# A change to a kernel

A Trainium2 kernel in Tile for eight cores. Each change is traced through the code before it is run; then its result is given, and at the end why.

## The inputs

From the reference program:

~~~python
kernel_name = 'mk_recurrent_d2_jaxref_r8_69b37c'
~~~

The reference program's inputs, by name, type and shape, before any split over the cores:

~~~text
L0_attn_x: bfloat16 [8, 512, 128]
L0_attn_Wq: bfloat16 [128, 128]
L0_attn_bq: bfloat16 [128]
L0_attn_Wk: bfloat16 [128, 128]
L0_attn_bk: bfloat16 [128]
L0_attn_Wv: bfloat16 [128, 128]
L0_attn_bv: bfloat16 [128]
L0_ffn_gate: bfloat16 [128, 8]
L0_ffn_W1: bfloat16 [8, 128, 256]
L0_ffn_b1: bfloat16 [8, 256]
L0_ffn_W2: bfloat16 [8, 256, 128]
L0_ffn_b2: bfloat16 [8, 128]
L1_attn_norm_w: bfloat16 [128]
L1_attn_in_proj_w: bfloat16 [512, 128]
L1_attn_conv_w: bfloat16 [256, 4]
L1_attn_conv_b: bfloat16 [256]
L1_attn_x_proj_w: bfloat16 [40, 256]
L1_attn_dt_proj_w: bfloat16 [256, 8]
L1_attn_dt_proj_b: bfloat16 [256]
L1_attn_A_log: bfloat16 [256, 16]
L1_attn_D: bfloat16 [256]
L1_attn_out_proj_w: bfloat16 [128, 256]
L1_ffn_centroids: bfloat16 [8, 128]
L1_ffn_gamma: bfloat16 [8, 128]
L1_ffn_beta: bfloat16 [8, 128]
L1_ffn_W1: bfloat16 [8, 512, 128]
L1_ffn_b1: bfloat16 [8, 512]
L1_ffn_W2: bfloat16 [8, 128, 512]
L1_ffn_b2: bfloat16 [8, 128]
~~~

## The kernel

This version passes the check below.

~~~python
import concourse.bass as bass
from concourse import mybir
from concourse.masks import make_identity
from contextlib import ExitStack
F32 = mybir.dt.float32
BF = mybir.dt.bfloat16
HF = mybir.dt.float16
AF = mybir.ActivationFunctionType
OP = mybir.AluOpType
AX = mybir.AxisListType
EPS = 1e-5
NEG = -1.0e30
T, D, TB = 512, 128, 4
E0, H0 = 8, 256
E1, F1 = 8, 512
DI, NS = 256, 16
def input_shard_spec():
    return {"L0_attn_x": (("core_a", "core_b", "hbm"), None, None)}
def kernel(tc, ins, outs):
    nc = tc.nc
    V, S, G, PE, SP = nc.vector, nc.scalar, nc.gpsimd, nc.tensor, nc.sync
    out = outs[0]
    with ExitStack() as ctx:
        cst = ctx.enter_context(tc.tile_pool(name="cst", bufs=1))
        wk = ctx.enter_context(tc.tile_pool(name="wk", bufs=1))
        rot = ctx.enter_context(tc.tile_pool(name="rot", bufs=4))
        pp = ctx.enter_context(tc.tile_pool(name="pp", bufs=1, space=bass.MemoryType.PSUM))
        flip, solo = [0], [False]
        def ps(name, tag=None, shape=(128, 512), dt=F32):
            if tag is None:
                flip[0] += 1
                tag = "pa" if solo[0] or flip[0] % 2 else "pb"
            bufs = {"pa": 3, "pb": 3, "acc": 2}[tag]
            return pp.tile(list(shape), dt, name=name, tag=tag, bufs=bufs)
        def sb(shape, dt, name, tag=None):
            return wk.tile(shape, dt, name=name, tag=tag or name)
        def con(shape, dt, name):
            return cst.tile(shape, dt, name=name)
        def mm(o, a, b, start=True, stop=True):
            PE.matmul(o, lhsT=a, rhs=b, start=start, stop=stop, skip_group_check=True)
        ctx.enter_context(tc.manual_schedule())
        S.preload_act_table_set("exp_and_others")
        wrm = con([128, T], BF, "wrm")
        V.memset(wrm[:], 0.0)
        def zpad(n, name, eng=V):
            t = con([128, n], BF, name)
            eng.memset(t[:], 0.0)
            return t
        vecs = zpad(128, "vecs")
        b20 = zpad(128, "b20")
        bvr = zpad(128, "bvr")
        idb = con([128, 128], BF, "idb")
        make_identity(nc, idb[:])
        cgb = zpad(128, "cgb")
        xpn = zpad(DI, "xpn")
        cbr = zpad(DI, "cbr")
        b11 = zpad(F1, "b11")
        b21 = zpad(128, "b21")
        nhalf = con([128, 4], F32, "nhalf")
        V.memset(nhalf[:], -0.5)
        xb = sb([128, TB, D], BF, "xb")
        gateb, wq, wkk, wv = con([128, E0], BF, "gateb"), con([128, 128], BF, "wq"), con([128, 128], BF, "wkk"), con([128, 128], BF, "wv")
        bqc = con([128, 1], BF, "bqc")
        w10 = con([128, E0, H0], BF, "w10")
        w20 = con([128, E0, 2, 128], BF, "w20")
        winp = con([128, 4, 128], BF, "winp")
        cwb = con([128, 2, 4], BF, "cwb")
        wout = con([128, DI], BF, "wout")
        dtp = con([128, 2, 8], BF, "dtp")
        alog = con([128, 2, NS], BF, "alog")
        w11t = con([128, 1, E1 * F1], BF, "w11t")
        w21t = con([128, 4, E1 * 128], BF, "w21t")
        SP.dma_start(out=xb[:].rearrange("p (h q) d -> p h (q d)", h=2), in_=ins["L0_attn_x"][0, :, :].rearrange("(h p q) d -> p h (q d)", h=2, q=2))
        S.dma_start(out=gateb[:], in_=ins["L0_ffn_gate"][:, :])
        SP.dma_start(out=wkk[:], in_=ins["L0_attn_Wk"][:, :])
        S.dma_start(out=wq[:], in_=ins["L0_attn_Wq"][:, :])
        S.dma_start(out=bqc[:], in_=ins["L0_attn_bq"][:].rearrange("(h o) -> h o", o=1))
        S.dma_start(out=wv[:], in_=ins["L0_attn_Wv"][:, :])
        G.dma_start(out=vecs[0:16, :], in_=ins["L0_ffn_b1"][:, :].rearrange("e (j h) -> (e j) h", h=128))
        G.dma_start(out=vecs[16:17, :], in_=ins["L1_attn_norm_w"][:].rearrange("(o h) -> o h", o=1))
        G.dma_start(out=vecs[17:19, :], in_=ins["L1_attn_dt_proj_b"][:].rearrange("(o h) -> o h", o=2))
        G.dma_start(out=vecs[19:21, :], in_=ins["L1_attn_D"][:].rearrange("(o h) -> o h", o=2))
        for q in range(2):
            SP.dma_start(out=w10[:, q * 4:q * 4 + 4, :], in_=ins["L0_ffn_W1"][q * 4:q * 4 + 4, :, :].rearrange("e d h -> d e h"))
        ones = con([128, T], BF, "ones")
        V.memset(ones[:], 1.0)
        SP.dma_start(out=bvr[0:1, :], in_=ins["L0_attn_bv"][:].rearrange("(o h) -> o h", o=1))
        SP.dma_start(out=cwb[:], in_=ins["L1_attn_conv_w"][:, :].rearrange("(i e) k -> e i k", e=128))
        SP.dma_start(out=cgb[0:8, :], in_=ins["L1_ffn_centroids"][:, :])
        SP.dma_start(out=cgb[8:16, :], in_=ins["L1_ffn_gamma"][:, :])
        SP.dma_start(out=cgb[16:24, :], in_=ins["L1_ffn_beta"][:, :])
        SP.dma_start(out=xpn[0:40, :], in_=ins["L1_attn_x_proj_w"][:, :])
        SP.dma_start(out=winp[:], in_=ins["L1_attn_in_proj_w"][:, :].rearrange("(i e) d -> e i d", e=128))
        SP.dma_start(out=dtp[:], in_=ins["L1_attn_dt_proj_w"][:, :].rearrange("(i e) k -> e i k", e=128))
        SP.dma_start(out=b20[0:8, :], in_=ins["L0_ffn_b2"][:, :])
        for q in range(2):
            SP.dma_start(out=w20[:, q * 4:q * 4 + 4, :, :], in_=ins["L0_ffn_W2"][q * 4:q * 4 + 4, :, :].rearrange("e (j h) d -> h e j d", h=128))
        SP.dma_start(out=wout[:], in_=ins["L1_attn_out_proj_w"][:, :])
        SP.dma_start(out=alog[:], in_=ins["L1_attn_A_log"][:, :].rearrange("(i e) k -> e i k", e=128))
        SP.dma_start(out=cbr[0:1, :], in_=ins["L1_attn_conv_b"][:].rearrange("(o h) -> o h", o=1))
        SP.dma_start(out=b11[0:8, :], in_=ins["L1_ffn_b1"][:, :])
        SP.dma_start(out=b21[0:8, :], in_=ins["L1_ffn_b2"][:, :])
        SP.dma_start_transpose(out=w11t[:], in_=ins["L1_ffn_W1"][:, :, :].rearrange("e f d -> (e f) d"))
        SP.dma_start_transpose(out=w21t[:], in_=ins["L1_ffn_W2"][:, :, :].rearrange("e d f -> (e d) f"))
        idh = con([128, 128], HF, "idh")
        G.tensor_copy(idh[:], idb[:])
        def warm(n, N=512):
            p = ps("pwarm", "pa" if solo[0] else "acc")
            for _ in range(n):
                mm(p[:, 0:N], wrm[:, 0:128], wrm[:, 0:N])
        warm(5)
        def stats(dst, src, nm, tbs):
            st = sb([128, len(tbs), 6], F32, nm + "st%d" % tbs[0])
            for k, t in enumerate(tbs):
                V.bn_stats(st[:, k, :], src[:, t, :])
            for k, t in enumerate(tbs):
                V.bn_aggr(dst[:, t, :], st[:, k, :])
        mv0 = sb([128, TB, 2], F32, "mv0")
        stats(mv0, xb, "l0", range(TB))
        r0 = sb([128, TB], F32, "r0")
        ve0 = sb([128, TB], F32, "ve0")
        V.tensor_scalar(ve0[:], mv0[:, :, 1], EPS, None, op0=OP.add)
        G.tensor_tensor(r0[:], ve0[:], nhalf[:], op=OP.pow)
        negi = con([128, 128], BF, "negi")
        G.tensor_scalar(negi[:], idb[:], NEG, 1.0, op0=OP.mult, op1=OP.mult)
        id2 = con([128, 128, 2], HF, "id2")
        G.tensor_copy(id2[:], idb[:].unsqueeze(2).to_broadcast([128, 128, 2]))
        pxr = ps("pxr")
        for t in range(TB):
            mm(pxr[:, t * 128:(t + 1) * 128], xb[:, t, :], idb[:])
        warm(3, 256)
        xtr = sb([128, T], BF, "xtr")
        S.copy(xtr[:], pxr[:])
        xn = sb([128, TB, D], HF, "xn")
        for t in range(TB):
            V.tensor_scalar(xn[:, t, :], xb[:, t, :], mv0[:, t, 0:1], r0[:, t:t + 1], op0=OP.subtract, op1=OP.mult)
        plg = ps("plg")
        for t in range(TB):
            mm(plg[:, t * 8:t * 8 + 8], xtr[:, t * 128:(t + 1) * 128], gateb[:])
        mm(plg[:, 32:40], ones[:, 0:128], gateb[:])
        pm = ps("pm")
        mm(pm[:, 0:128], wq[:], wkk[:])
        mm(pm[:, 128:129], wkk[:], bqc[:])
        mqk = con([128, 128], HF, "mqk")
        S.mul(mqk[:], pm[:, 0:128], 1.0 / 128)
        ccol = con([128, 1], F32, "ccol")
        S.mul(ccol[:], pm[:, 128:129], 1.0 / 128)
        warm(4, 256)
        pxt = ps("pxt")
        for t in range(TB):
            mm(pxt[:, t * 128:(t + 1) * 128], xn[:, t, :], idh[:])
        xnt = sb([128, T], HF, "xnt")
        S.copy(xnt[:, 0:256], pxt[:, 0:256])
        V.tensor_copy(xnt[:, 256:512], pxt[:, 256:512])
        pm2 = ps("pm2")
        mm(pm2[:, 256:384], wv[:], idb[:])
        mm(pm2[:, 384:512], vecs[:], idb[:])
        vcol = con([128, 24], F32, "vcol")
        V.tensor_copy(vcol[:], pm2[:, 384:408])
        wvt = con([128, 128], HF, "wvt")
        S.copy(wvt[:], pm2[:, 256:384])
        def b3(a):
            return a.unsqueeze(2).to_broadcast([128, TB, 8])
        def gating():
            lg = sb([128, TB, 8], F32, "lg")
            V.tensor_tensor(lg[:], plg[:, 32:40].unsqueeze(1).to_broadcast([128, TB, 8]), b3(mv0[:, :, 0]), op=OP.mult)
            V.tensor_tensor(lg[:], plg[:, 0:32].rearrange("p (t e) -> p t e", e=8), lg[:], op=OP.subtract)
            m1 = sb([128, TB], F32, "m1")
            V.tensor_reduce(m1[:], lg[:], axis=AX.X, op=OP.max)
            dl = sb([128, TB, 8], F32, "dl")
            V.tensor_tensor(dl[:], lg[:], b3(m1[:]), op=OP.subtract)
            V.tensor_tensor(dl[:], dl[:], b3(r0[:]), op=OP.mult)
            ex0 = sb([128, TB, 8], F32, "ex0")
            S.activation(ex0[:], dl[:], AF.Exp)
            eq = sb([128, TB, 8], F32, "eq")
            V.tensor_scalar(eq[:], dl[:], 0.0, NEG, op0=OP.is_ge, op1=OP.mult)
            V.tensor_tensor(eq[:], eq[:], dl[:], op=OP.add)
            m2 = sb([128, TB], F32, "m2")
            V.tensor_reduce(m2[:], eq[:], axis=AX.X, op=OP.max)
            mk = sb([128, TB, 8], F32, "mk")
            V.tensor_tensor(mk[:], dl[:], b3(m2[:]), op=OP.is_ge)
            yield
            V.tensor_tensor(mk[:], mk[:], ex0[:], op=OP.mult)
            ssum = sb([128, TB], F32, "ssum")
            V.tensor_reduce(ssum[:], mk[:], axis=AX.X, op=OP.add)
            zsum = sb([128, TB], F32, "zsum")
            V.tensor_reduce(zsum[:], ex0[:], axis=AX.X, op=OP.add)
            V.scalar_tensor_tensor(ssum[:], zsum[:], 1e-12, ssum[:], op0=OP.mult, op1=OP.max)
            V.reciprocal(ssum[:], ssum[:])
            V.tensor_tensor(wgt[:], mk[:], b3(ssum[:]), op=OP.mult)
            V.tensor_copy(wgp[:, :, 0:8], wgt[:])
            yield
        wgt = sb([128, TB, 8], F32, "wgt")
        wgp = sb([128, TB, 128], HF, "wgp")
        G.memset(wgp[:], 0.0)
        ohp = sb([128, TB, 128], HF, "ohp")
        amp = sb([128, TB, 128], HF, "amp")
        G.memset(ohp[:], 0.0)
        G.memset(amp[:], 0.0)
        cdg = con([128, 2, 4, 128], BF, "cdg")
        cw32 = con([128, 2, 4], F32, "cw32")
        G.tensor_copy(cw32[:], cwb[:])
        for i in range(2):
            for k in range(4):
                G.tensor_scalar(cdg[:, i, k, :], idb[:], cw32[:, i, k:k + 1], 1.0, op0=OP.mult, op1=OP.mult)
        ddg = con([128, 2, 128], HF, "ddg")
        for i in range(2):
            G.tensor_scalar(ddg[:, i, :], idb[:], vcol[:, 19 + i:20 + i], 0.5, op0=OP.mult, op1=OP.mult)
        cvw = con([128, 2, 4, 128], HF, "cvw")
        zw, wot = con([128, 2, 128], HF, "zw"), con([128, 2, 128], HF, "wot")
        xpt = con([128, 2, 128], HF, "xpt")
        dtpt = con([128, DI], BF, "dtpt")
        cgt = con([128, 24], F32, "cgt")
        centh = con([128, 8], BF, "centh")
        wdt = con([128, 2, DI], HF, "wdt")
        dtpp = con([128, 2, 128], BF, "dtpp")
        G.memset(dtpp[:], 0.0)
        G.tensor_copy(dtpp[:, :, 0:8], dtp[:])
        xpz = con([128, DI], BF, "xpz")
        G.memset(xpz[:], 0.0)
        G.tensor_copy(xpz[0:8, :], xpn[0:8, :])
        G.memset(xpt[:], 0.0)
        def prep1():
            for i in range(2):
                p = ps("pcw")
                mm(p[:], winp[:, i, :], cdg[:, i, :, :].rearrange("p k d -> p (k d)"))
                V.tensor_scalar(cvw[:, i, :, :].rearrange("p k d -> p (k d)"), p[:], vcol[:, 16:17], None, op0=OP.mult)
        def prep2():
            p = ps("pzw")
            for i in range(2):
                mm(p[:, i * 128:(i + 1) * 128], winp[:, 2 + i, :], idb[:])
                mm(p[:, 256 + i * 128:384 + i * 128], wout[:, i * 128:(i + 1) * 128], idb[:])
            S.mul(zw[:].rearrange("p i d -> p (i d)"), p[:, 0:256], vcol[:, 16:17])
            S.mul(wot[:].rearrange("p i d -> p (i d)"), p[:, 256:512], 0.5)
            p = ps("pxp")
            for i in range(2):
                mm(p[:, i * 128:(i + 1) * 128], xpn[:, i * 128:(i + 1) * 128], idb[:])
                mm(p[:, 256 + i * 128:384 + i * 128], dtpp[:, i, :], idb[:])
            S.copy(dtpt[:], p[:, 256:512])
            S.mul(xpt[:, :, 0:40], p[:, 0:256].rearrange("p (i d) -> p i d", d=128)[:, :, 0:40], 0.5)
        def prep3():
            p = ps("pwd")
            for i in range(2):
                mm(p[:, i * 256:(i + 1) * 256], xpz[:, i * 128:(i + 1) * 128], dtpt[:])
            S.mul(wdt[:].rearrange("p i d -> p (i d)"), p[:], 0.5)
        def prep0():
            p = ps("pcg")
            mm(p[:, 0:128], cgb[:], idb[:])
            V.tensor_copy(cgt[:], p[:, 0:24])
        nega = con([128, 2, NS], F32, "nega")
        a0 = sb([128, E0, 2, T], HF, "a0", "big")
        l1n = [0]
        DV = (6, 8, 9, 11, 12, 14)
        def l1(n, dve=()):
            for _ in range(n):
                k = l1n[0]
                l1n[0] += 1
                e, j = k // 2, k % 2
                p = ps("pu0")
                mm(p[:], w10[:, e, j * 128:(j + 1) * 128], xnt[:])
                bcol = vcol[:, k:k + 1]
                if k in dve:
                    V.tensor_scalar(a0[:, e, j, :], p[:], bcol, 0.0, op0=OP.add, op1=OP.max)
                else:
                    S.activation(a0[:, e, j, :], p[:], AF.Relu, bias=bcol)
        warm(3, 256)
        pg = ps("pg")
        mm(pg[:], mqk[:], xnt[:])
        gT = sb([128, T], HF, "gT")
        S.activation(gT[:], pg[:], AF.Identity, bias=ccol[:])
        gt = gating()
        next(gt)
        l1(2)
        nmx = sb([128, TB], BF, "nmx")
        for lb in range(TB):
            sl = slice(lb * 128, (lb + 1) * 128)
            p = ps("psc")
            mm(p[:], gT[:, sl], xnt[:], True, False)
            mm(p[:, sl], idb[:], negi[:], False, True)
            V.tensor_reduce(nmx[:, lb:lb + 1], p[:], axis=AX.X, op=OP.max, negate=True)
        pvv = ps("pvv")
        for t in range(TB):
            sl = slice(t * 128, (t + 1) * 128)
            mm(pvv[:, sl], xnt[:, sl], wvt[:], True, False)
            mm(pvv[:, sl], ones[:, 0:128], bvr[:], False, True)
        v1 = sb([128, TB, 129], HF, "v1")
        G.memset(v1[:, :, 128:129], 1.0)
        S.copy(v1[:, :, 0:128], pvv[:].rearrange("p (t d) -> p t d", d=128))
        prep0()
        G.tensor_copy(centh[:], cgt[:, 0:8])
        w11g = con([128, E1, F1], HF, "w11g")
        bet8 = con([128, E1, 128], BF, "bet8")
        G.memset(bet8[:], 0.0)
        for e in range(E1):
            G.tensor_copy(bet8[:, e, e:e + 1], cgt[:, 16 + e:17 + e])
        b1f = con([128, F1], HF, "b1f")
        for e in range(E1):
            G.tensor_scalar(w11g[:, e, :], w11t[:, 0, e * F1:(e + 1) * F1], cgt[:, 8 + e:9 + e], 1.0, op0=OP.mult, op1=OP.mult)
        l1(3)
        next(gt)
        pt = sb([128, TB, T], HF, "pt", "pt")
        for mb in range(TB):
            sl = slice(mb * 128, (mb + 1) * 128)
            p = ps("pst")
            mm(p[:], xnt[:, sl], gT[:], True, False)
            mm(p[:, sl], idb[:], negi[:], False, False)
            for lb in range(TB):
                mm(p[:, lb * 128:(lb + 1) * 128], nmx[:, lb:lb + 1].to_broadcast([128, 128]), idb[:], False, lb == TB - 1)
            S.activation(pt[:, mb, :], p[:], AF.Exp)
            l1(2, DV)
        l1(3, DV)
        pwt = ps("pwt")
        for t in range(TB):
            mm(pwt[:, t * 128:(t + 1) * 128], wgp[:, t, :], idh[:])
        wgT = sb([128, T], HF, "wgT")
        S.copy(wgT[:], pwt[:])
        rs = sb([128, TB], F32, "rs")
        att = sb([128, TB, D], F32, "att")
        def att_out(k):
            if True:
                pk = ps("patt")
                for q in range(2):
                    lb = 2 * k + q
                    for mb in range(TB):
                        mm(pk[:, q * 129:(q + 1) * 129], pt[:, mb, lb * 128:(lb + 1) * 128], v1[:, mb, :], mb == 0, mb == TB - 1)
                pv3 = pk[:, 0:258].rearrange("p (t d) -> p t d", d=129)
                V.reciprocal(rs[:, 2 * k:2 * k + 2], pv3[:, :, 128])
                for q in range(2):
                    lb = 2 * k + q
                    V.tensor_scalar(att[:, lb, :], pv3[:, q, 0:128], rs[:, lb:lb + 1], 0.5, op0=OP.mult, op1=OP.mult)
        pmoe = ps("pmoe", "acc")
        x1 = sb([128, TB, D], F32, "x1")
        mv1 = sb([128, TB, 2], F32, "mv1")
        va = sb([128, TB], F32, "va")
        rr = sb([128, TB], F32, "rr")
        hn = sb([128, TB, D], HF, "hn")
        hnt = sb([128, T + 4], HF, "hnt")
        G.memset(hnt[:, 0:4], 0.0)
        hnr = hnt[:, 4:T + 4].rearrange("p (h c q) -> p h q c", h=2, q=2)
        th0 = sb([128, T], F32, "th0")
        pend = []
        def acc_flush(keep=0):
            while len(pend) > keep:
                t, hf, yw = pend.pop(0)
                sl = slice(t * 128, (t + 1) * 128)
                for e4 in range(4):
                    mm(pmoe[:, sl], idh[:], yw[:, e4, :], False, hf == 1 and e4 == 3)
        def moe0_tb(t, hook=None):
            sl = slice(t * 128, (t + 1) * 128)
            mm(pmoe[:, sl], wgT[:, sl], b20[:], t == 0, False)
            for hf in range(2):
                p = ps("py0")
                for e4 in range(4):
                    e = hf * 4 + e4
                    for j in range(2):
                        mm(p[:, e4 * 128:(e4 + 1) * 128], a0[:, e, j, sl], w20[:, e, j, :], j == 0, j == 1)
                acc_flush(1)
                if hook is not None and hf == 1:
                    hook()
                yw = rot.tile([128, 4, 128], HF, name="yw")
                if hf == 0:
                    V.tensor_tensor(yw[:], p[:].rearrange("p (e d) -> p e d", d=128),
                                    wgt[:, t, hf * 4:hf * 4 + 4].unsqueeze(2).to_broadcast([128, 4, 128]), op=OP.mult)
                else:
                    for e4 in range(4):
                        S.mul(yw[:, e4, :], p[:, e4 * 128:(e4 + 1) * 128], wgt[:, t, 4 + e4:5 + e4])
                pend.append((t, hf, yw))
        ve1 = sb([128, TB], F32, "ve1")
        rho = sb([128, TB], F32, "rho")
        xn1 = sb([128, TB, D], HF, "xn1")
        def x1_half(k):
            cs = slice(k * 256, (k + 1) * 256)
            ts = slice(2 * k, 2 * k + 2)
            S.activation(th0[:, cs], pmoe[:, cs], AF.Tanh, scale=0.5)
            xv = x1[:, ts, :].rearrange("p t d -> p (t d)")
            V.scalar_tensor_tensor(xv, th0[:, cs], 1.0, pmoe[:, cs], op0=OP.add, op1=OP.mult)
            V.tensor_tensor(xv, xv, att[:, ts, :].rearrange("p t d -> p (t d)"), op=OP.mult)
            V.tensor_tensor(xv, xv, xb[:, ts, :].rearrange("p t d -> p (t d)"), op=OP.add)
            stats(mv1, x1, "l1", [2 * k, 2 * k + 1])
            V.tensor_scalar(va[:, ts], mv1[:, ts, 1], 1.0 + EPS, EPS * EPS, op0=OP.mult, op1=OP.add)
            G.tensor_tensor(rr[:, ts], va[:, ts], nhalf[:, ts], op=OP.pow)
        def rho_both():
            G.tensor_scalar(ve1[:], mv1[:, :, 1], EPS, 1.0, op0=OP.add, op1=OP.mult)
            G.tensor_tensor(rho[:], ve1[:], nhalf[:], op=OP.pow)
            G.tensor_tensor(rho[:], rho[:], va[:], op=OP.mult)
            G.tensor_tensor(rho[:], rho[:], rr[:], op=OP.mult)
        def xn1_all():
            for t in range(TB):
                V.tensor_scalar(xn1[:, t, :], hn[:, t, :], rho[:, t:t + 1], None, op0=OP.mult)
        def hn_half(k):
            for t in (2 * k, 2 * k + 1):
                V.tensor_scalar(hn[:, t, :], x1[:, t, :], mv1[:, t, 0:1], rr[:, t:t + 1], op0=OP.subtract, op1=OP.mult)
        pht = [None]
        def ht_half(k):
            pht[0] = ps("pht")
            for t in (2 * k, 2 * k + 1):
                mm(pht[0][:, t * 128:(t + 1) * 128], hn[:, t, :], idh[:])
            S.copy(hnr[:, k, :, :], pht[0][:, k * 256:(k + 1) * 256].rearrange("p (b c) -> p b c", b=2))
        K = 256
        x1f = x1[:].rearrange("p t d -> p (t d)")
        xi, pdt, pcb, pzz, zth, cls, R = {}, {}, {}, {}, {}, {}, {}
        zs = sb([128, 2, T], HF, "zs")
        dlt = sb([128, 2, T], F32, "dlt")
        du = sb([128, 2, T], HF, "du")
        dut = sb([128, TB, DI], HF, "dut")
        bt = sb([128, 8, TB, 2], HF, "bt")
        bd = sb([128, 8, TB, 128, 2], HF, "bd", "big")
        crep = sb([128, NS, T], HF, "crep")
        mrep = sb([128, E1, T], HF, "mrep")
        oht = sb([128, T], HF, "oht")
        mx = sb([128, TB], F32, "mx")
        al = sb([128, TB], F32, "al")
        am = sb([128, TB, 8], F32, "am")
        amT = sb([128, T], HF, "amT")
        c40 = con([128, 1], F32, "c40")
        G.memset(c40[:], 40.0)
        def hs(k):
            return slice(k * K, (k + 1) * K)
        ths = {}
        def conv(k):
            xi[k] = sb([128, 2, K], HF, "xi%d" % k)
            for i in range(2):
                p = ps("pxi", "pb")
                for c in range(4):
                    mm(p[:, 0:K], cvw[:, i, c, :], hnt[:, 1 + c + k * K:1 + c + k * K + K], c == 0, False)
                mm(p[:, 0:K], cbr[:, i * 128:(i + 1) * 128], ones[:, 0:K], False, True)
                th = rot.tile([128, K], F32, name="th")
                S.activation(th[:], p[:, 0:K], AF.Tanh, scale=0.5)
                ths[k, i] = th, p
        def xi_v(k, i):
            th, p = ths[k, i]
            V.scalar_tensor_tensor(xi[k][:, i, :], th[:], 1.0, p[:, 0:K], op0=OP.add, op1=OP.mult)
        def chain_z():
            for k in range(2):
                p = ps("pz")
                for i in range(2):
                    mm(p[:, i * K:(i + 1) * K], zw[:, i, :], hnt[:, 4 + k * K:4 + k * K + K])
                zsb = rot.tile([128, 2 * K], HF, name="zsb", bufs=2)
                zr = rot.tile([128, 2 * K], F32, name="zr", bufs=2)
                S.mul(zsb[:], p[:], 2.0)
                S.activation(zr[:], p[:], AF.Relu, bias=c40[:])
                yield
                S.activation(zr[:], zr[:], AF.Exp, scale=-1.0, bias=c40[:])
                yield
                S.activation(zr[:], zr[:], AF.Ln, bias=1.0)
                yield
                S.activation(zr[:], zr[:], AF.Exp, scale=-1.0)
                G.tensor_tensor(zs[:, :, hs(k)], zr[:].rearrange("p (i c) -> p i c", i=2), zsb[:].rearrange("p (i c) -> p i c", i=2), op=OP.mult)
                yield
        def front_b(k):
            p = ps("pdt", "acc")
            for i in range(2):
                for j in range(2):
                    mm(p[:, i * K:(i + 1) * K], wdt[:, j, i * 128:(i + 1) * 128], xi[k][:, j, :], j == 0, j == 1)
            pdt[k] = p
            p = ps("pcb")
            for i in range(2):
                mm(p[:, 0:K], xpt[:, i, :], xi[k][:, i, :], i == 0, i == 1)
            for b in range(2):
                for i in range(2):
                    mm(p[:, K + b * 16:K + b * 16 + 16], xi[k][:, i, b * 128:(b + 1) * 128], xpt[:, i, 8:24], i == 0, i == 1)
            pcb[k] = p
        def softplus_a(k, i):
            cl = rot.tile([128, K], F32, name="cl")
            V.tensor_scalar(cl[:], pdt[k][:, i * K:(i + 1) * K], vcol[:, 17 + i:18 + i], 40.0, op0=OP.add, op1=OP.min)
            cls[k, i] = cl
        def softplus_e(k, i):
            S.activation(cls[k, i][:], cls[k, i][:], AF.Exp)
        def softplus_l(k, i):
            S.activation(cls[k, i][:], cls[k, i][:], AF.Ln, bias=1.0)
        cdr = nc.dram_tensor("cdr", [2, NS, K], HF)
        mdr = nc.dram_tensor("mdr", [2, E1, K], HF)
        def c_out(k):
            csb = sb([128, K], HF, "csb%d" % k)
            (S.copy if k else V.tensor_copy)(csb[0:40, :], pcb[k][0:40, 0:K])
            SP.dma_start(out=cdr[k, :, :], in_=csb[24:40, :])
        def c_rep(k, q):
            SP.dma_start(out=crep[:, q * 8:(q + 1) * 8, hs(k)], in_=cdr[k, q * 8:(q + 1) * 8, :].partition_broadcast(128))
        def m_rep(k):
            SP.dma_start(out=mrep[:, :, hs(k)], in_=mdr[k, :, :].partition_broadcast(128))
        def b_out(k):
            V.tensor_copy(bt[:, :, 2 * k:2 * k + 2, :], pcb[k][:, K:K + 32].rearrange("p (b a c) -> p a b c", b=2, c=2))
        def mk_bd(sp, eng=V, ts=slice(0, TB), n=TB):
            eng.tensor_tensor(bd[:, sp, ts, :, :], id2[:].unsqueeze(1).to_broadcast([128, n, 128, 2]),
                              bt[:, sp, ts, :].unsqueeze(2).to_broadcast([128, n, 128, 2]), op=OP.mult)
        def bd_half(sp, k, eng=V):
            mk_bd(sp, eng, slice(2 * k, 2 * k + 2), 2)
        def delta(k, i):
            dl(k, i)
            du_(k, i)
        def dl(k, i):
            V.scalar_tensor_tensor(dlt[:, i, hs(k)], pdt[k][:, i * K:(i + 1) * K], vcol[:, 17 + i:18 + i], cls[k, i][:], op0=OP.add, op1=OP.max)
        def du_(k, i):
            V.scalar_tensor_tensor(du[:, i, hs(k)], dlt[:, i, hs(k)], 0.5, xi[k][:, i, :], op0=OP.mult, op1=OP.mult)
        def dut_t(k, i, sc=1.0):
            p = ps("pdu")
            for b in range(2):
                t = 2 * k + b
                mm(p[:, b * 128:(b + 1) * 128], du[:, i, t * 128:(t + 1) * 128], idh[:])
            S.mul(dut[:, 2 * k:2 * k + 2, i * 128:(i + 1) * 128], p[:, 0:K].rearrange("p (t d) -> p t d", d=128), sc)
        def route_a1(k):
            R["psc", k] = ps("psc1")
            for b in range(2):
                mm(R["psc", k][:, b * 8:b * 8 + 8], hnr[:, k, b, :], centh[:])
        def route_a2(k):
            ts = slice(2 * k, 2 * k + 2)
            sc = R["psc", k][:, 0:16].rearrange("p (t e) -> p t e", e=8)
            V.tensor_reduce(mx[:, ts], sc, axis=AX.X, op=OP.max)
            V.tensor_tensor(ohp[:, ts, 0:8], sc, mx[:, ts].unsqueeze(2).to_broadcast([128, 2, 8]), op=OP.is_ge)
        def route_b(k):
            p = ps("poh")
            for b in range(2):
                mm(p[:, b * 128:(b + 1) * 128], ohp[:, 2 * k + b, :], idh[:])
            V.tensor_copy(oht[:, hs(k)].rearrange("p (c b) -> p b c", b=2), p[:, 0:K].rearrange("p (b c) -> p b c", b=2))
            SP.dma_start(out=mdr[k, :, :], in_=oht[0:8, hs(k)])
        def chain_r():
            V.tensor_tensor(al[:], rho[:], mx[:], op=OP.mult)
            V.tensor_scalar(al[:], al[:], -1.0, 80.0, op0=OP.mult, op1=OP.min)
            yield
            S.activation(al[:], al[:], AF.Exp)
            yield
            yield
            V.tensor_scalar(al[:], al[:], 1.0, None, op0=OP.add)
            V.reciprocal(al[:], al[:])
            V.tensor_tensor(am[:], ohp[:, :, 0:8], b3(al[:]), op=OP.mult)
            V.tensor_copy(amp[:, :, 0:8], am[:])
            yield
            yield
            p = ps("pam")
            for t in range(TB):
                mm(p[:, t * 128:(t + 1) * 128], amp[:, t, :], idh[:])
            S.copy(amT[:], p[:])
        def chain_f():
            vb = sb([128, T], F32, "vb")
            sp1 = sb([128, T], F32, "sp1", "th0")
            for k in range(2):
                S.activation(vb[:, hs(k)], pdt[k][:, K:2 * K], AF.Identity, bias=vcol[:, 18:19])
            for _ in range(3):
                yield
            G.tensor_scalar(sp1[:], vb[:], 40.0, 1.0, op0=OP.min, op1=OP.mult)
            yield
            yield
            S.activation(sp1[:], sp1[:], AF.Exp)
            S.activation(sp1[:], sp1[:], AF.Ln, bias=1.0)
            yield
            V.tensor_tensor(dlt[:, 1, :], vb[:], sp1[:], op=OP.max)
            for k in range(2):
                G.tensor_tensor(du[:, 1, hs(k)], dlt[:, 1, hs(k)], xi[k][:, 1, :], op=OP.mult)
            yield
            yield
            dut_t(0, 1, 0.5)
            yield
            dut_t(1, 1, 0.5)
        def b1fold():
            p = ps("pb1", "pb")
            for e in range(E1):
                mm(p[:], bet8[:, e, :], w11t[:, 0, e * F1:(e + 1) * F1], e == 0, False)
                if e in (1, 5):
                    yield
            mm(p[:], idb[:], b11[:], False, True)
            R["pb1"] = p
        def chain_m():
            xm = sb([128, E1, T], HF, "xm")
            a1 = sb([128, 4, T], HF, "a1", "pt")
            def mask(k, e):
                V.tensor_tensor(xm[:, e:e + 2, hs(k)], hnt[:, 4 + k * K:4 + k * K + K].unsqueeze(1).to_broadcast([128, 2, K]),
                                mrep[:, e:e + 2, hs(k)], op=OP.mult)
            def layer1(k):
                for f2 in range(2):
                    p = ps("pu1")
                    for g in range(2):
                        f = f2 * 2 + g
                        o = p[:, g * K:(g + 1) * K]
                        for e in range(E1):
                            mm(o, w11g[:, e, f * 128:(f + 1) * 128], xm[:, e, hs(k)], e == 0, False)
                            if g * 8 + e in (5, 11):
                                yield
                        mm(o, b1f[:, f * 128:(f + 1) * 128], oht[:, hs(k)], False, True)
                    S.activation(a1[:, f2 * 2:f2 * 2 + 2, hs(k)], p[:].rearrange("p (f c) -> p f c", f=2), AF.Relu)
                    yield
            mask(0, 0)
            mask(0, 2)
            mask(0, 4)
            mask(0, 6)
            yield
            for _ in layer1(0):
                yield
            acc = ps("pffn", "acc")
            a1r = a1[:].rearrange("p f (h c q) -> p f h q c", h=2, q=2)
            pend = []
            def flush(keep):
                while len(pend) > keep:
                    t, hf, yw = pend.pop(0)
                    for e4 in range(4):
                        mm(acc[:, t * 128:(t + 1) * 128], idh[:], yw[:, e4, :], False, hf == 1 and e4 == 3)
            for t in range(TB):
                sl = slice(t * 128, (t + 1) * 128)
                if t == 2:
                    for _ in layer1(1):
                        yield
                for hf in range(2):
                    p = ps("py1")
                    for f in range(4):
                        mm(p[:], a1r[:, f, t // 2, t % 2, :], w21t[:, f, hf * 512:(hf + 1) * 512], f == 0, f == 3)
                        if f == 1:
                            flush(1)
                            yield
                    if hf == 0:
                        mm(acc[:, sl], amT[:, sl], b21[:], t == 0, False)
                        mm(acc[:, sl], idh[:], xn1[:, t, :], False, False)
                    yw = rot.tile([128, 4, 128], HF, name="yw")
                    for e4 in range(4):
                        S.mul(yw[:, e4, :], p[:, e4 * 128:(e4 + 1) * 128], am[:, t, hf * 4 + e4:hf * 4 + e4 + 1])
                    pend.append((t, hf, yw))
                    if t == 0:
                        mask(1, 4 * hf)
                        mask(1, 4 * hf + 2)
                    yield
            flush(1)
            yield
            flush(0)
            yield
            sg = sb([128, T], F32, "sg")
            S.activation(sg[:], acc[:], AF.Relu, bias=c40[:])
            S.activation(sg[:], sg[:], AF.Exp, scale=-1.0, bias=c40[:])
            yield
            S.activation(sg[:], sg[:], AF.Ln, bias=1.0)
            S.activation(sg[:], sg[:], AF.Exp, scale=-1.0)
            yield
            yield
            g1 = sb([128, T], F32, "g1", "att")
            V.tensor_tensor(g1[:], acc[:], sg[:], op=OP.mult)
            R["g1"] = g1
        pbs, das, hcs, py = {}, {}, {}, {}
        N = 2 * NS
        yz = sb([128, 2, T], HF, "yz")
        yzr = yz[:].rearrange("p i (h c q) -> p i h q c", h=2, q=2)
        def stage_a(u):
            i, s_ = divmod(u, NS)
            da = rot.tile([128, T], F32, name="da", bufs=5)
            S.activation(da[:], dlt[:, i, :], AF.Exp, scale=nega[:, i, s_:s_ + 1])
            das[u] = da
        def stage_b(u):
            i, s_ = divmod(u, NS)
            pb = ps("pb", "pb")
            for t in range(TB):
                mm(pb[:, t * 128:(t + 1) * 128], dut[:, t, i * 128:(i + 1) * 128], bd[:, s_ // 2, t, :, s_ % 2])
            pbs[u] = pb
        def stage_s(u):
            i, s_ = divmod(u, NS)
            h = rot.tile([128, T], HF, name="h", bufs=9)
            V.tensor_tensor_scan(h[:], das.pop(u)[:], pbs.pop(u)[:], 0.0, op0=OP.mult, op1=OP.add)
            hc = rot.tile([128, T], HF, name="hc", bufs=9)
            (V if u == N - 1 else G).tensor_tensor(hc[:], h[:], crep[:, s_, :], op=OP.mult)
            hcs[u] = hc
        def stage_y(u):
            i, s_ = divmod(u, NS)
            if s_ == 0:
                py[i] = ps("py", "pa" if i else "acc")
                for k in range(2):
                    mm(py[i][:, hs(k)], ddg[:, i, :], xi[k][:, i, :], k == 0, False)
            mm(py[i][:], idh[:], hcs.pop(u)[:], False, s_ == NS - 1)
        every, mine = {}, {}
        for k in range(2):
            every[k] = sb([128, 8, K], BF, "every%d" % k)
            mine[k] = sb([128, K], BF, "mine%d" % k)
        prep1()
        moe0_tb(0)
        att_out(0)
        att_out(1)
        moe0_tb(1)
        prep2()
        moe0_tb(2, lambda: x1_half(0))
        prep3()
        moe0_tb(3)
        S.activation(nega[:], alog[:], AF.Exp)
        hn_half(0)
        acc_flush()
        solo[0] = True
        x1_half(1)
        ht_half(0)
        bf = b1fold()
        next(bf)
        conv(0)
        V.tensor_scalar(nega[:], nega[:], -1.0, None, op0=OP.mult)
        xi_v(0, 0)
        hn_half(1)
        next(bf)
        xi_v(0, 1)
        ht_half(1)
        route_a1(0)
        conv(1)
        S.preload_act_table_set("natural_log_exp_and_others")
        route_a2(0)
        xi_v(1, 0)
        route_b(0)
        xi_v(1, 1)
        front_b(0)
        rho_both()
        softplus_a(0, 0)
        softplus_e(0, 0)
        softplus_l(0, 0)
        b_out(0)
        bd_half(0, 0, G)
        c_out(0)
        m_rep(0)
        front_b(1)
        softplus_a(1, 0)
        softplus_e(1, 0)
        softplus_l(1, 0)
        dl(0, 0)
        b_out(1)
        du_(0, 0)
        bd_half(0, 1, G)
        mk_bd(1, G)
        mk_bd(2, G)
        c_out(1)
        c_rep(0, 0)
        c_rep(1, 0)
        for _ in bf:
            pass
        warm(3, 256)
        dl(1, 0)
        dut_t(0, 0)
        stage_a(0)
        du_(1, 0)
        dut_t(1, 0)
        route_a1(1)
        stage_a(1)
        route_a2(1)
        LAG, AHEAD, yn = 6, 3, [0]
        stage_b(0)
        V.tensor_copy(b1f[:], R["pb1"][:])
        stage_b(1)
        stage_a(2)
        stage_b(2)
        chains = [chain_f(), chain_r(), chain_m(), chain_z()]
        m_from = 1
        with tc.collective(replica_groups=[list(range(8))], shared_outs=[every[0][:], every[1][:]], sems=2) as cc:
            for u in range(N):
                stage_s(u)
                if u == 0:
                    route_b(1)
                    c_rep(0, 1)
                    c_rep(1, 1)
                    m_rep(1)
                if u in (2, 4, 6, 8, 10):
                    mk_bd(u // 2 + 2)
                if u + AHEAD < N:
                    stage_a(u + AHEAD)
                if u >= 1:
                    next(chains[0], None)
                if u >= 1:
                    next(chains[1], None)
                if u >= 1:
                    next(chains[3], None)
                if u >= m_from:
                    next(chains[2], None)
                    if u in (3, 5, 7, 8, 9, 10, 11, 12, 13):
                        next(chains[2], None)
                if u < 2:
                    warm(4 + 4 * u, 256)
                if u == 6:
                    xn1_all()
                if yn[0] >= NS + 1 and "yz0" not in R:
                    R["yz0"] = True
                    V.tensor_tensor(yz[:, 0, :], py[0][:], zs[:, 0, :], op=OP.mult)
                if u + AHEAD < N:
                    stage_b(u + AHEAD)
                while len(hcs) > (LAG if u < 16 else max(2, LAG - (u - 14) // 3)):
                    stage_y(yn[0])
                    yn[0] += 1
            for _ in chains[2]:
                pass
            po = ps("po", "pb")
            for t in range(TB):
                sl = slice(t * 128, (t + 1) * 128)
                mm(po[:, sl], idh[:], xn1[:, t, :], t == 0, False)
                mm(po[:, sl], yzr[:, 0, t // 2, t % 2, :], wot[:, 0, :], False, False)
            for u in range(yn[0], N):
                stage_y(u)
            x1f = x1[:].rearrange("p t d -> p (t d)")
            x2 = sb([128, T], F32, "x2", "th0")
            for k in range(2):
                V.tensor_tensor(yz[:, 1, hs(k)], py[1][:, hs(k)], zs[:, 1, hs(k)], op=OP.mult)
            for k in range(2):
                for b in range(2):
                    t = 2 * k + b
                    mm(po[:, t * 128:(t + 1) * 128], yzr[:, 1, k, b, :], wot[:, 1, :], False, True)
                V.tensor_tensor(x2[:, hs(k)], po[:, hs(k)], R["g1"][:, hs(k)], op=OP.mult)
                V.tensor_tensor(mine[k][:], x2[:, hs(k)], x1f[:, hs(k)], op=OP.add)
                cc.remote_dma_broadcast_einops(every[k][:], mine[k][:], remote_sem=cc.sems[k], repeat="R p f -> S p R f")
                cc.wait_inc(cc.sems[k], 16, acquire=[every[k][:]])
            for k in range(2):
                SP.dma_start(out=out[:, k * K:(k + 1) * K, :].rearrange("r (p q) d -> p r (q d)", q=2), in_=every[k][:])
~~~

## The check

Each version is built for the chip and then run in the instruction-level simulator with its race detector on. The run must end, and the outputs must be finite and agree with the reference within bounds. A version can fail by a data race, a semaphore race, a deadlock, NaN or inf, wrong values, a read of memory that it has not written, or a refusal by the build. The simulator fills memory that was never written with NaN and refuses most reads of bytes that still belong to an earlier tile. Tile gives a tile its slot at its first write; tiles of one tag take their slots in the order in which the code first writes them, while other ready work may be reordered; a deadlock over slots is found when the kernel is built.

## Change 1, to the kernel above

~~~diff
--- before.py
+++ after.py
@@ -519,7 +519,6 @@
             yield
             S.activation(al[:], al[:], AF.Exp)
             yield
-            yield
             V.tensor_scalar(al[:], al[:], 1.0, None, op0=OP.add)
             V.reciprocal(al[:], al[:])
             V.tensor_tensor(am[:], ohp[:, :, 0:8], b3(al[:]), op=OP.mult)
@@ -537,7 +536,7 @@
                 S.activation(vb[:, hs(k)], pdt[k][:, K:2 * K], AF.Identity, bias=vcol[:, 18:19])
             for _ in range(3):
                 yield
-            G.tensor_scalar(sp1[:], vb[:], 40.0, 1.0, op0=OP.min, op1=OP.mult)
+            V.tensor_scalar(sp1[:], vb[:], 40.0, None, op0=OP.min)
             yield
             yield
             S.activation(sp1[:], sp1[:], AF.Exp)
@@ -756,14 +755,13 @@
                     next(chains[3], None)
                 if u >= m_from:
                     next(chains[2], None)
-                    if u in (3, 5, 7, 8, 9, 10, 11, 12, 13):
+                    if 3 <= u <= 11:
                         next(chains[2], None)
                 if u < 2:
                     warm(4 + 4 * u, 256)
-                if u == 6:
+                if u == 4:
                     xn1_all()
-                if yn[0] >= NS + 1 and "yz0" not in R:
-                    R["yz0"] = True
+                if u == 25:
                     V.tensor_tensor(yz[:, 0, :], py[0][:], zs[:, 0, :], op=OP.mult)
                 if u + AHEAD < N:
                     stage_b(u + AHEAD)
~~~

### Trace

1. Hunks.
 - Hunk 1 drops one `yield` in `chain_r`, so `al`, `am`, `amp`, `pam` (tag "pa") and `amT` come one trip earlier.
 - Hunk 2 moves the `min` into `sp1` (tag "th0") from G to V.
 - Hunk 3a changes the trips that give `chain_m` a second step ("pa" tiles `pu1`, `py1`; "acc" tile `pffn`).
 - Hunk 3b moves `xn1_all` to u=4.
 - Hunk 3c fixes the `yz[:, 0, :]` multiply at u=25 and drops the `R["yz0"]` flag.

2. `chain_r` by trips, first call at u=1. u=1: `al` from `rho` and `mx`; `rho_both()` and `route_a2(1)` stand before the loop. u=2: `S.activation(al...Exp)`. u=3: add, reciprocal, `am`, `amp`. u=4: a bare yield. u=5: `pam` and `S.copy(amT[:], p[:])`. V at u=3 waits for S at u=2, and S waits for V at u=1; both point backwards in program order, so no cycle arises.

3. `chain_m` by calls. Call 1 does the four masks. `layer1(0)` yields at counts 5 and 11 and after the relu, twice, giving six yields over calls 2 to 7 and resuming in call 8. Call 8 finishes the generator and starts `py1` t=0, hf=0. Call 9 reads `amT`, `xn1` and `am`. With `3 <= u <= 11`: u=1 is call 1, u=2 call 2, u=3 calls 3-4, u=4 calls 5-6, u=5 calls 7-8, u=6 calls 9-10. Is anything read before it is written? `amT` is written at u=5 and `am` at u=3, both before call 9 at u=6. Closed by the call count.

4. `xn1_all` at u=4 runs after that trip's chain calls. Its first reader, `mm(acc[:, sl], idh[:], xn1[:, t, :], False, False)`, is in call 9 at u=6. Left at u=6 it would have come after the read; at u=4 it comes before. Its inputs `hn` and `rho` are complete before the loop.

5. "acc" has two slots. `stage_y(0)` runs at the end of u=6, when seven `hcs` exceed LAG 6. Call 9 now writes `pffn` earlier in the same trip, whereas the old set put call 9 at u=7. The order of first writes is therefore `pdt` 0, `pdt` 1, `pffn`, `py[0]`: a swap. Can this block? The last reads of both `pdt` tiles are the `vb` activations at u=1, so both slots become free; no "acc" tile follows, as `po` is "pb" and `py[1]` is "pa". Each bank is opened by its own `start=True`, and the Trainium skill (PSUM) says that clear covers only the bank it writes. Separate slots hold separate banks, so neither group loses its bits.

6. "pa" has three slots. The second `pu1` opens at u=4 (call 5). At u=5 `pam` and the second `pz` are first written while it is open, and call 7 then finishes it. Three tiles at most; the `py1` of call 8 comes after the relu that frees `pu1` is issued. `pam` and `pz` are evacuated by S instructions standing ahead of that relu, and neither waits for it. At u=9 and u=10 one `pdu` shares with one open tile. No cycle.

7. Late trips: u=11 holds calls 19-20, u=12 call 21, u=13 call 22. The old set also had nine extras, all used by u=13, so the schedule agrees from then on. The last `py1` finishes in call 29 at u=20, and `stage_y(16)` opens `py[1]` at the end of u=20. The chain ends with `g1` in call 35 at u=26.

8. Second-half masks now start at u=6. `m_rep(1)` is issued at u=0, and `mask(1, ...)` writes `xm` at u=6 and 7. `layer1(1)` starts in call 16 at u=9. Their order holds.

9. `V.tensor_scalar(sp1[:], vb[:], 40.0, None, op0=OP.min)` has SBUF operands and the one-operation form used for `ve0`. At u=4 `vb` is written (u=1); the Exp follows at u=6, `dlt` at u=7, `dut_t` at u=9 and 10, before `stage_b(16)` at u=13. The multiplication by 1.0 that is lost changes no value. `th0` is last read in `x1_half(1)`, and `x2` comes after the loop.

10. Is `py[0]` complete at u=25? The limit at u=24 is 6-(10//3)=3, so yn=25-3=22, above the 16 needed. `zs` ends at call 8 (u=8). The reader of `yz[:, 0]` is `po` after the loop. The multiply runs exactly once and the removed flag has no other reader.

11. Ranking: no fault remains. The riskiest new access is call 9's read of `amT` and `xn1` at u=6; `S.copy(amT[:], p[:])` at u=5 and `xn1_all()` at u=4 close it. The swapped "acc" order is closed by the `pdt` reads at u=1. The forecast is a pass.

Verdict before the run: it passes the check (chance of passing: 92 in 100).

### Result

The version passed the check.

## Why change 1 passed

A near version read memory that it had not written, or went out of bounds:

~~~text
concourse.bass_interp.WorkerFailure: Worker process crashed during simulation: 1 (exit code 1), 2 (exit code 1), 3 (exit code 1), 4 (exit code 1), 5 (exit code 1), 6 (exit code 1), 7 (exit code 1), 8 (exit code 1)
Worker 1 raised RuntimeError: Attempt to read data for sbuf tensor xn1_482 (id: 94) accessed memory that's uninitialized
(The other workers' errors are in this exception's `raised`, and on stderr.)
~~~

From that version to this one:

~~~diff
--- before.py
+++ after.py
@@ -760,5 +760,5 @@
                 if u < 2:
                     warm(4 + 4 * u, 256)
-                if u == 6:
+                if u == 4:
                     xn1_all()
                 if u == 25:
~~~

`chain_m` now takes two steps on every trip of `if 3 <= u <= 11:`. By u=5 it has made eight calls, so call 9 falls at u=6. Call 9 issues `mm(acc[:, sl], idh[:], xn1[:, t, :], False, False)`, the first read of `xn1`. Before the change, u=4 had no second step, call 9 fell at u=7, and `if u == 6: xn1_all()` came first.

Within a trip the `next(chains[2], None)` calls stand above `xn1_all()`, so at u=6 the write would follow the read in program order. Tile takes its dependencies from that order, so no wait could repair it.

The line that keeps this right is `if u == 4:`, which writes all of `xn1` two trips before the read. `hn` and `rho` are ready before the loop.

The near version differs only there, with `if u == 6:`. Its message, an uninitialized read of "sbuf tensor xn1_482", is the read in call 9. The rule comes from the code's order and the message: a tile must be written ahead of its reader in the order the code issues them.

`amT`, read in the same call, comes from `chain_r` at u=5. The new "acc" order, `pffn` before `py[0]`, is safe because both `pdt` tiles are last read at u=1.

On a chip. No chip run of this version is shown, and a pass in the simulator leaves that open.

The trace in hindsight. The forecast was right. Step 4 decided it, with the call count of step 3: call 9 recounts to u=6, and "Left at u=6 it would have come after the read" is the near version's failure. The recount gives `pam` at u=5, `layer1(1)` from call 16 at u=9, call 29 at u=20, `g1` in call 35 at u=26, and yn=22 after u=24. The pass settles the doubts of steps 5 and 6: the swapped first writes of "acc" and the three "pa" slots gave no deadlock. The trace named no second fault.

To carry over. When a change makes a Python generator interleaved with a loop advance faster, recount which trip each of its first reads falls in, and check that the tile's write is issued in an earlier trip or above the generator's call in the same trip.
